# A change to a kernel

A Trainium2 kernel in raw Bass. Each change is traced through the code before it is run; then its result is given, and at the end why.

## The kernel

This version passes the check below. Parts that the changes do not touch are left out, as marked.

~~~python
import concourse.bass as bass
from concourse import mybir
from contextlib import ExitStack
def kernel_body(
    nc: bass.Bass,
    x: bass.AP,
    src: bass.AP,
    dst: bass.AP,
    edge_attr: bass.AP,
    edge_type: bass.AP,
    edge_weight: bass.AP,
    W1n: bass.AP,
    b1n: bass.AP,
    W2n: bass.AP,
    b2n: bass.AP,
    W1e: bass.AP,
    b1e: bass.AP,
    W2e: bass.AP,
    b2e: bass.AP,
    res_w: bass.AP,
    dp_scale: bass.AP,
    gamma: bass.AP,
# ... lines 23 to 27 left out
):
# ... lines 29 to 31 left out
    ALU = mybir.AluOpType
    ACT = mybir.ActivationFunctionType
    AX = mybir.AxisListType
    P = 128
    N, F = x.shape
    E, DE = edge_attr.shape
    R, B = w_comp.shape
    H = W1n.shape[1]
    SLOPE, EPS = 0.1, 1e-5
    assert F == 64 and H == P and DE * 4 == P and B == 4 and 2 * F == P
    NB = -(-N // P)
    PAIRS = NB // 2
    assert NB == 2 * PAIRS and PAIRS % 2 == 1
    J = 4
    ST = P * J
    FULL = E // ST
    TAIL_P = (E - FULL * ST) // J
    assert TAIL_P * J == E - FULL * ST and 0 < TAIL_P < P
    BODY = 10
    BODIES = FULL // BODY
    assert FULL == BODY * BODIES
    TILES = FULL + 1
    V = 2
    HALF = BODY // V
    TURN = 2 * HALF
    LAST = FULL // V
    LOOPS = LAST // TURN
    assert LAST * V == FULL and LAST == LOOPS * TURN + HALF and BODIES == 2 * LOOPS + 1
    CH, REST = 5, 3
    CHUNKS = (NB - REST) // CH + 1
    assert CH * (CHUNKS - 1) + REST == NB and REST <= CH and CH * F <= 512
    EARLY = 3
    MAIN_ROWS = (CHUNKS - 1) * CH * P
    LAST_P, LAST_R = divmod(N - MAIN_ROWS, REST)
    assert LAST_P < P and 0 < LAST_R and CHUNKS % 2 == 0
    RC = FULL // P
    R_REST = FULL - RC * P
    node_table = nc.dram_tensor("node_table", (NB * P, F), f32, kind="Internal").ap()
    rel_table = nc.dram_tensor("rel_table", (NB * P * R, F), f32, kind="Internal").ap()
    src_begin = src[0 : BODY * ST].rearrange("(s p j) -> p s j", p=P, j=J)
    weight_flat = edge_weight.rearrange("e o -> (e o)")
    attr_groups = edge_attr[0 : FULL * ST, :].rearrange("(g s p r) k -> g p s (r k)", s=HALF, p=P, r=V * J)
    attr_rest = edge_attr[FULL * ST : E, :].rearrange("(p j) k -> p (j k)", j=J)
    ctx = ExitStack()
    with ctx:
        def sb(name, shape, dt=f32):
            return ctx.enter_context(nc.sbuf_tensor(name, shape, dt))
        def pb(name, shape, dt=f32):
            return ctx.enter_context(nc.psum_tensor(name, shape, dt))
        def sem(name):
            return ctx.enter_context(nc.semaphore(name))
        x_sb = sb("x_sb", [P, NB, F])
        acc = sb("acc", [P, 2, (NB + 1) * P])
        work = sb("work", [P, NB * F])
# ... lines 86 to 100 left out
        assert at_w + 2 * CH <= NB * F - P
        DST, SRC, TYPE, WEIGHT = range(4)
        RCH = RC + 2
        raw_lists = acc[:, 1, 0 : 4 * RCH * ST].rearrange("p (n c e) -> p n c e", n=4, c=RCH)
        int_lists = acc[:, 1, 0 : 3 * RCH * ST].bitcast(i32).rearrange("p (n c e) -> p n c e", n=3, c=RCH)
        src_turned = acc[:, 1, 4 * RCH * ST : 4 * RCH * ST + TILES * J].bitcast(i32).rearrange("p (t j) -> p t j", j=J)
        at_terms = 4 * RCH * ST + TILES * J
        rel_terms = acc[0:F, 1, at_terms : at_terms + R * F].rearrange("p (r f) -> p r f", r=R)
        rel_rows = acc[:, 1, 0 : CH * R * F].rearrange("p (b q) -> p b q", b=CH)
        fresh = acc[:, 1, CH * R * F : CH * (R + 1) * F].rearrange("p (b f) -> p b f", b=CH)
        to_turn = acc[:, 1, CH * (R + 1) * F : CH * (R + 1) * F + CH * P]
        rows = sb("rows", [P, BODY, J, F])
        attr = sb("attr", [P, 2, HALF, V * J * DE])
        src_ix = sb("src_ix", [P, BODY, J], i32)
        rel = sb("rel", [P, TILES + 1, J])
        row_ix = sb("row_ix", [P, TILES, J], i32)
        enorm = sb("enorm", [P, TILES, J])
        x_pair = rows[:, 0, :, :].rearrange("p (k b) f -> p k (b f)", k=2)
        attrT = sb("attrT", [P, V * P])
        node_xT = [attrT[:, 0:P], rows[:, 1, 0:2, :].rearrange("p j f -> p (j f)")]
        low = sb("low", [P, 2, 2 * P])
        hid = sb("hid", [P, 2, 2 * P])
        low_pair = low[:, :, :].rearrange("p k n -> p (k n)")
        hid_pair = hid[:, :, :].rearrange("p k n -> p (k n)")
        rel_pairs = rel[:, :, :].rearrange("p (q t) j -> p q (t j)", t=V)
        ident = sb("ident", [P, P])
        fold = sb("fold", [P, F])
        iota_i = work_i[:, NB * F - P : NB * F]
# ... lines 129 to 170 left out
        var = norm_stats[:, 1, :]
        ps_T = pb("ps_T", [P, 512])
        ps_z = pb("ps_z", [P, 512])
        ps_o = [pb(f"ps_o{k}", [P, 512]) for k in range(2)]
# ... lines 175 to 178 left out
        iota_ps = ps_x[:, 2 * P : 3 * P]
        ps_xT = ps_T[:, V * P : (V + 1) * P]
        sums = [[[ps_agg0, ps_agg1], [ps_agg0, ps_agg1]], [[ps_agg0, ps_agg1], [ps_z, ps_T]]]
        ps_span = [ps_agg0, ps_agg1]
        ps_rel = [ps_fin, ps_agg0]
        centred = ps_fin[:, 0 : CH * F].rearrange("p (b f) -> p b f", f=F)
        inv_std = ps_fin[:, CH * F : CH * F + CH]
        node_z = [ps_z, ps_x]
        node_psT = [ps_T, ps_agg0]
        list_banks = [ps_o[0], ps_o[1], ps_z, ps_fin]
        s_hidden_const = sem("s_hidden_const")
# ... lines 190 to 229 left out
        s_out = sem("s_out")
        attr_loaded = [sem(f"attr_loaded{h}") for h in range(2)]
        src_first = sem("src_first")
        gathered = [[sem(f"gathered{l}_{u}") for u in range(BODY)] for l in range(2)]
        transposed = sem("transposed")
        attr_copied = sem("attr_copied")
        mm1_done = sem("mm1_done")
        low_ready = sem("low_ready")
        hid_ready = sem("hid_ready")
        mm2_done = sem("mm2_done")
        msg_ready = [[sem(f"msg_ready{l}_{v}") for v in range(V)] for l in range(2)]
        weights_staged = sem("weights_staged")
        rel_moved = [sem(f"rel_moved{l}") for l in range(2)]
        copies_begun = sem("copies_begun")
        norms_begun = sem("norms_begun")
        products_begun = sem("products_begun")
        loads_begun = sem("loads_begun")
        scattered = [[sem(f"scattered{l}_{v}") for v in range(V)] for l in range(2)]
        added = [[sem(f"added{l}_{v}") for v in range(V)] for l in range(2)]
        half_done = [sem(f"half_done{l}") for l in range(2)]
        x_onehot_ready = [sem(f"x_onehot_ready{l}") for l in range(2)]
        x_scattered = [sem(f"x_scattered{l}") for l in range(2)]
        x_added = [sem(f"x_added{l}") for l in range(2)]
        chunk_steps = sem("chunk_steps")
        var_ready = sem("var_ready")
        std_ready = sem("std_ready")
        root_tables = sem("root_tables")
        normed = [sem(f"normed{l}") for l in range(2)]
        fin_read = [sem(f"fin_read{l}") for l in range(2)]
        block_copied = [sem(f"block_copied{l}") for l in range(2)]
# ... lines 260 to 263 left out
        MM2_LEAD, SUM_LEAD, ADD_LEAD = 1, 2, [2, 3]
        def is_fixed(p):
            return isinstance(p, int)
        def pairs_of(halves):
            if is_fixed(halves) and halves >= BODIES:
                return LAST - HALF + EARLY if halves == BODIES else LAST + 1
            return halves * HALF
        def blocks_in(c):
            return REST if is_fixed(c) else CH
        def width(p):
            return 1 if is_fixed(p) and p == LAST else V
        def next_chunk(engine, done, limit, k, work_on):
            engine.reg_load(limit, final[0:1, bass.ds(k, 1)])
            with engine.If(engine.snap(done) < engine.snap(limit)):
                work_on(engine.snap(done, min_val=0, max_val=CHUNKS - 2))
                engine.reg_add(done, done, 1)
        def part_of_chunk(engine, done, limit, k, part, work_on):
            engine.reg_load(limit, final[0:1, bass.ds(k, 1)])
            with engine.If(engine.snap(done) < engine.snap(limit)):
                work_on(engine.snap(done, min_val=0, max_val=CHUNKS - 2), PARTS[part])
                if part == len(PARTS) - 1:
                    engine.reg_add(done, done, 1)
        def remaining_chunks(engine, done, limit, work_on):
            engine.reg_load(limit, final[0:1, BODIES + 1 : BODIES + 2])
            with engine.While(lambda: engine.snap(done) < engine.snap(limit)):
                work_on(engine.snap(done, min_val=0, max_val=CHUNKS - 2))
                engine.reg_add(done, done, 1)
            work_on(CHUNKS - 1)
        def along_partitions(a):
            return a.rearrange("(p o) -> p o", o=1)
        def to_all(a, n):
            return a.rearrange("(o f) -> o f", o=1).to_broadcast([P, n])
        HIDDEN_CONSTS = (
            (W1n_d[0:F, 0, :], W1n),
# ... lines 298 to 300 left out
        NODE_CONSTS = (
# ... lines 302 to 304 left out
        SCALE_CONSTS = (
# ... lines 306 to 309 left out
        EDGE_CONSTS = tuple(
            (W1e_d[(2 * pr + h) * DE : (2 * pr + h + 1) * DE, pr, h * F : h * F + F], W1e)
            for pr in range(2) for h in range(2)
        ) + (
# ... lines 314 to 316 left out
            (b1e_c[F:P, :], along_partitions(b1e)),
            (gamma_r[:], to_all(gamma, F)),
            (beta_r[:], to_all(beta, F)),
            (hbias_r[:], to_all(h_bias, F)),
            (basis[:], rel_basis.rearrange("b i o -> i b o")),
            (wcomp_r[:].rearrange("p r b -> p (r b)"), to_all(w_comp.rearrange("r b -> (r b)"), R * B)),
        )
        ZERO_PARTS = 12
        ZERO_PART = (NB + 1) * P // ZERO_PARTS
        ZERO_FIRST, CAST_FIRST, PARTS_AT, REL_W_FIRST = 2, 27, 12, 17
        SPANS_AT = (32, 33, 35, 36, 38, 39, 41, 42, 44, 45)
        NORM_AFTER = 1
        PARTS = ((0, 2), (2, 4), (4, CH))
        PART_AFTER = (2, 3, 4)
        FIRST = CH
        CUT = 6 * CH
        NODE_STORES = CHUNKS // 2 + 1
        TILE_GATHERS = 16 * J
        @block.sync
        def _(sp):
            x_main = x[0:MAIN_ROWS, :].rearrange("(c p b) f -> p c (b f)", p=P, b=CH)
            x_slots = x_sb[:, 0 : NB - REST, :].rearrange("p (c b) f -> p c (b f)", b=CH)
            in_first, in_main = FIRST // CH, CUT // CH
            sp.dma_start(x_slots[:, 0:in_first, :], x_main[:, 0:in_first, :]).then_inc(s_x_first, 16)
            sp.wait_ge(s_zero, 4)
# ... lines 342 to 351 left out
            ).then_inc(s_x_rest, 16)
            def load_list(n, a):
                o = raw_lists if n == WEIGHT else int_lists
                sp.dma_start(
                    o[:, n, 0:RC, :], a[0 : RC * P * ST].rearrange("(c p e) -> p c e", c=RC, p=P)
                ).then_inc(list_loaded[n], 16)
                sp.dma_start(
                    o[0:R_REST, n, RC, :], a[RC * P * ST : FULL * ST].rearrange("(p e) -> p e", e=ST)
                ).then_inc(list_loaded[n], 16)
                sp.dma_start(
                    o[0:1, n, RC + 1, 0 : TAIL_P * J], a[FULL * ST : E].rearrange("(o e) -> o e", o=1)
                ).then_inc(list_loaded[n], 16)
            def load_attr(h, g):
                sp.dma_start(attr[:, h, :, :], attr_groups[g]).then_inc(attr_loaded[h], 16)
            def load_attr_tail():
                sp.dma_start(attr[0:TAIL_P, 1, 0, 0 : J * DE], attr_rest).then_inc(attr_loaded[1], 16)
            done, limit = (sp.alloc_register(f"sp_{n}") for n in ("done", "limit"))
            rel_chunks = rel_table[0 : MAIN_ROWS * R].rearrange("(c p b r) f -> c p b (r f)", b=CH, p=P, r=R)
            rel_last = rel_table[MAIN_ROWS * R :].rearrange("(p b r) f -> p b (r f)", p=P, r=R)
            out_chunks = out[0:MAIN_ROWS, :].rearrange("(c p b) f -> c p b f", b=CH, p=P)
            def store_rel(c):
                parts = [(b, b + 1) for b in range(REST)] if is_fixed(c) else [(0, CH)]
                for lo, hi in parts:
                    sp.wait_ge(rel_staged, c * CH + hi)
                    sp.sem_inc(loads_begun, 1)
                    table = rel_last if is_fixed(c) else rel_chunks[c]
                    sp.dma_start(table[:, lo:hi, :], rel_rows[:, lo:hi, :]).then_inc(table2_ready, 16)
            def store_out(c):
                sp.wait_ge(normed[1], c + 1)
                if isinstance(c, int):
                    lo = c * CH
                    sp.dma_start(
                        out[MAIN_ROWS : N - LAST_R, :].rearrange("(p b) f -> p b f", b=REST), x_sb[0:LAST_P, lo:NB, :]
                    ).then_inc(s_out, 16)
                    sp.dma_start(
                        out[N - LAST_R : N, :].rearrange("(p b) f -> p b f", p=1),
                        x_sb[LAST_P : LAST_P + 1, lo : lo + LAST_R, :],
                    ).then_inc(s_out, 16)
                    return
                sp.dma_start(out_chunks[c], x_sb[:, bass.ds(c * CH, CH), :]).then_inc(s_out, 16)
            def layer0_loads():
                sp.reg_mov(done, 0)
                with sp.Fori(0, LOOPS - 1) as i:
                    for h in range(2):
                        sp.wait_ge(transposed, i * TURN + (h + 1) * HALF)
                        load_attr(h, i * 2 + (2 + h))
                        next_chunk(sp, done, limit, i * 2 + h, store_rel)
                sp.wait_ge(transposed, (BODIES - 2) * HALF)
                load_attr(0, BODIES - 1)
                next_chunk(sp, done, limit, BODIES - 3, store_rel)
                sp.wait_ge(transposed, (BODIES - 1) * HALF)
                load_attr_tail()
                next_chunk(sp, done, limit, BODIES - 2, store_rel)
            def layer1_stores():
                sp.reg_mov(done, 0)
                with sp.Fori(0, BODIES - 1) as i:
                    sp.wait_ge(added[1][1], i * HALF + (HALF + ADD_LEAD[1]))
                    next_chunk(sp, done, limit, i + 1, store_out)
            for o, a in SCALE_CONSTS:
                sp.dma_start(o, a).then_inc(s_scale_const, 16)
            for o, a in EDGE_CONSTS:
                sp.dma_start(o, a).then_inc(s_edge_const, 16)
            sp.dma_start(src_ix[:, :, :], src_begin).then_inc(src_first, 16)
            for h in range(2):
                load_attr(h, h)
            for n, a in enumerate((dst, src, edge_type, weight_flat)):
                load_list(n, a)
            sp.wait_ge(s_b2e, 1)
            for q in range(V * J):
                sp.dma_start(b2e_3[:, q * F : (q + 1) * F], b2e_parts[:, :, :]).then_inc(s_b2e3, 16)
            two = 2 * CH
            table_v = node_table[0 : MAIN_ROWS - CH * P, :].rearrange("(i c p b) f -> i p c (b f)", c=2, p=P, b=CH)
            with sp.Fori(0, CHUNKS // 2 - 1) as i:
                sp.wait_ge(node_out, i * CH + CH)
                sp.dma_start(
                    table_v[i], xt_all[:, bass.ds(i * two, two), :].rearrange("p (c b) f -> p c (b f)", c=2)
                ).then_inc(table_ready, 16)
# ... lines 429 to 443 left out
        def _(pool):
# ... lines 445 to 447 left out
            nc.gpsimd.memset(x_sb[:, NB - REST :, :], 0.0).then_inc(s_zero, 1)
            nc.gpsimd.memset(ident[:], 0.0).then_inc(s_pool, 1)
            nc.gpsimd.iota(iota_i, pattern=[[1, P]], base=0, channel_multiplier=0).then_inc(s_pool, 1)
            nc.gpsimd.memset(zero_c[:], 0.0).then_inc(s_pool, 1)
            pool.wait_ge(s_pool, 3)
            nc.gpsimd.affine_select(
                out=ident[:], in_=ident[:], compare_op=ALU.not_equal, fill=1.0, base=0,
                pattern=[[-1, P]], channel_multiplier=1,
            ).then_inc(s_pool, 1)
# ... lines 457 to 459 left out
            def stage(q):
                if q >= 2:
                    pool.wait_ge(node_T, q - 1)
                nc.gpsimd.tensor_copy(
                    x_pair[:, q % 2, :], x_sb[:, 2 * q : 2 * q + 2, :].rearrange("p b f -> p (b f)")
                ).then_inc(node_staged, 1)
            def zero(k):
                nc.gpsimd.memset(acc[:, 0, k * ZERO_PART : (k + 1) * ZERO_PART], 0.0).then_inc(acc_zeroed, 1)
            def cast(n, c):
                if c == 0:
                    pool.wait_ge(list_loaded[n], 16 * 3)
                rows_c, m = ((P, ST), (R_REST, ST), (1, TAIL_P * J))[max(0, c - RC + 1)]
                nc.gpsimd.tensor_copy(
                    raw_lists[0:rows_c, n, c, 0:m], int_lists[0:rows_c, n, c, 0:m]
                ).then_inc(dst_cast if n == DST else lists_cast, 1)
# ... lines 475 to 486 left out
            def gather(l, t):
# ... lines 488 to 490 left out
                else:
                    lists = src_ix if t < BODY else src_turned
                if l == 0 and t == 0:
                    pool.wait_ge(src_first, 16)
                if l == 0 and t == BODY:
                    pool.wait_ge(list_taken, 5)
                if t >= BODY:
                    pool.wait_ge(msg_ready[l][t % V], (t - BODY) // V + 1 + MSG_LEAD)
                n = P if t < FULL else TAIL_P
                for j in range(J):
                    nc.gpsimd.indirect_dma_start(
# ... lines 502 to 512 left out
        def _(act):
# ... lines 514 to 520 left out
            def node_copy(q, k):
                act.wait_ge(node_T, q + 1)
                nc.scalar.copy(node_xT[k], node_psT[k][:, 0:P]).then_inc(node_copied, 1)
            def node_lower(q, k):
                act.wait_ge(node_mm1, q + 1)
                nc.scalar.activation(
                    low[:, k, :], node_z[k][:, 0 : 2 * P], ACT.Identity, bias=b1n_low[:], scale=SLOPE
                ).then_inc(node_low, 1)
# ... lines 529 to 537 left out
            node_lower(PAIRS - 1, 0)
            act.wait_ge(s_edge_const, 16 * len(EDGE_CONSTS))
            nc.scalar.mul(b1e_low[:], b1e_c[:], SLOPE).then_inc(s_setup, 1)
            act.wait_ge(s_setup, 2)
            lead = act.alloc_register("act_lead")
            def count(p):
                return lead
            def edge_copy(p):
                w = width(p) * P
                act.wait_ge(transposed, p + 1 if is_fixed(p) else count(p))
                if width(p) == V:
                    nc.scalar.copy(
                        attrT[:, :].rearrange("k (t q c) -> k c t q", t=V, c=V),
                        ps_T[:, 0:w].rearrange("k (c t q) -> k c t q", t=V, c=V),
                    ).then_inc(attr_copied, 1)
                else:
                    nc.scalar.copy(attrT[:, 0:w], ps_T[:, 0:w]).then_inc(attr_copied, 1)
            def edge_lower(p):
                act.wait_ge(mm1_done, p + 1 + MM1_LEAD if is_fixed(p) else count(p))
                nc.scalar.activation(
                    low_pair, ps_z[:, :], ACT.Identity, bias=b1e_low[:], scale=SLOPE
                ).then_inc(low_ready, 1)
            def step(p):
                if not is_fixed(p):
                    edge_lower(p)
                    edge_copy(p)
                    act.reg_add(lead, lead, 1)
                    return
                if p + 2 <= LAST:
                    edge_lower(p + 2)
                if p + 3 <= LAST:
                    edge_copy(p + 3)
            def stage_weights(k, h, n):
                nc.scalar.copy(
                    ps_o[h][:, 0 : n * J],
                    enorm[:, bass.ds(k * BODY, n), :].rearrange("p t j -> p (t j)"),
                ).then_inc(weights_staged, 1)
            copied, rooted, limit = (act.alloc_register(f"act_{n}") for n in ("copied", "rooted", "limit"))
            tabled = act.alloc_register("act_tabled")
            def root(count, n):
                act.wait_ge(var_ready, count)
                of_blocks = var[:, 0:n]
                nc.scalar.activation(of_blocks, of_blocks, ACT.Sqrt, bias=eps_c[:], scale=1.0 / F).then_inc(std_ready, 1)
            def copy_blocks(l, c, halves):
                if isinstance(c, int):
                    return
                act.wait_ge(half_done[l], halves)
                act.wait_ge(added[l][1], pairs_of(halves) + ADD_LEAD[1])
                act.wait_ge(block_turned[l], c * CH + 1)
                nc.scalar.copy(
                    to_turn.rearrange("k (b p) -> k b p", b=CH),
                    acc[:, 0, bass.ds(c * (CH * P), CH * P)].rearrange("k (p b) -> k b p", b=CH),
                ).then_inc(block_copied[l], 1)
            def copy0(c, halves):
                copy_blocks(0, c, halves)
                if isinstance(c, int):
                    act.wait_ge(block_turned[0], c * CH + (REST + 1))
                else:
                    act.wait_ge(block_copied[0], c + 1)
                act.sem_inc(root_tables, 1)
                n = (REST + 1 if is_fixed(c) else CH) * P
                nc.scalar.copy(
                    acc[:, 0, bass.ds(c * (CH * P), n)], zero_c[:].to_broadcast([P, n])
                ).then_inc(chunk_zeroed, 1)
            def roots0(c):
                for norm in range(2):
                    root(c * 2 + (norm + 1), blocks_in(c))
            def finish1(c, halves):
                copy_blocks(1, c, halves)
                root(c + (2 * CHUNKS + 1), blocks_in(c))
            def rel_copies(c, part=None):
                lo, hi = part or (0, blocks_in(c))
                if lo == 0:
# ... lines 611 to 613 left out
                    act.wait_ge(table2_ready, c * 16)
                    act.sem_inc(copies_begun, 1)
                def turned(b):
                    act.wait_ge(x_turned, c * CH + (b + 1))
                    nc.scalar.copy(xT[:, b % 2, :], ps_xT[0:F, :]).then_inc(xT_ready, 1)
# ... lines 619 to 624 left out
            def finish0(c):
                copy0(c, BODIES + 1)
                roots0(c)
                rel_copies(c)
            act.wait_ge(s_pads, 2)
            for n, o in ((SRC, src_turned), (WEIGHT, enorm)):
                for c, bank in enumerate(list_banks):
# ... lines 632 to 634 left out
                    nc.scalar.copy(o[:, c * P : c * P + t, :], turned[:, 0:t, :]).then_inc(list_taken, 1)
                nc.scalar.copy(o[0:TAIL_P, FULL, :], turned[0:TAIL_P, t, :]).then_inc(list_taken, 1)
            act.reg_mov(tabled, 0)
            act.reg_mov(copied, 0)
# ... lines 639 to 646 left out
            def half_of_layer0(k, pairs):
                for u, p in enumerate(pairs):
                    step(p)
                    if u == NORM_AFTER:
                        next_chunk(act, rooted, limit, k, roots0)
                    if u in PART_AFTER:
                        part_of_chunk(act, tabled, limit, k, PART_AFTER.index(u), rel_copies)
# ... lines 654 to 674 left out
            def half_of_layer1(i, h):
                act.wait_ge(msg_ready[1][1], i * TURN + ((h + 1) * HALF + MSG_LEAD))
                k = i * 2 + (2 + h)
                stage_weights(k, h, 1 if is_fixed(k) and k == BODIES else BODY)
                next_chunk(act, copied, limit, i * 2 + (h + 1), lambda c: finish1(c, i * 2 + (h + 1)))
# ... lines 680 to 687 left out
        def _(dve):
            steps = [0]
            def link(ins):
                steps[0] += 1
                ins.then_inc(s_dve, 1)
                dve.wait_ge(s_dve, steps[0])
# ... lines 694 to 698 left out
            def node_hidden(q, k):
                dve.wait_ge(node_low, q + 1)
                nc.vector.scalar_tensor_tensor(
                    hid[:, k, :], node_z[k][:, 0 : 2 * P], b1n_c[:], low[:, k, :], ALU.add, ALU.max
                ).then_inc(node_hid, 1)
            def node_store(q, k):
                dve.wait_ge(node_mm2, q + 1)
                nc.vector.tensor_tensor(
                    xt_all[:, bass.ds(q * 2, 2), :],
                    ps_o[k][:, 0 : 2 * F].rearrange("p (b f) -> p b f", b=2),
                    b2n_r[:].rearrange("p (o f) -> p o f", o=1).to_broadcast([P, 2, F]),
                    ALU.add,
                ).then_inc(node_out, 1)
            def take_part(t):
                link(nc.vector.tensor_copy(b2e_parts[:, t, :], (b2e_res if t else b2e_f)[:]))
                if t == 2:
                    dve.sem_inc(s_b2e, 1)
            def take_rest(t):
                link(nc.vector.tensor_copy(b2e_up[:], b2e_parts[:, t, :]))
                link(nc.vector.tensor_tensor(b2e_res[:], (b2e_res if t else b2e_f)[:], b2e_up[:], ALU.subtract))
            def rel_term(b):
                if b == 0:
                    dve.wait_ge(s_edge_const, 16 * len(EDGE_CONSTS))
                link(nc.vector.tensor_tensor(
                    rel_terms if b else rel_w[:],
                    basis[:, b : b + 1, :].to_broadcast([F, R, F]),
                    wcomp_r[0:F, :, b : b + 1].to_broadcast([F, R, F]),
                    ALU.mult))
            def rel_add(b):
                link(nc.vector.tensor_tensor(rel_w[:], rel_w[:], rel_terms, ALU.add))
                if b == B - 1:
                    dve.sem_inc(rel_w_ready, 1)
            def span(v, c):
                if v == 0 and c == 0:
                    dve.wait_ge(dst_cast, RCH)
                rows_c, m = ((P, ST), (R_REST, ST), (1, TAIL_P * J))[max(0, c - RC + 1)]
                link(nc.vector.tensor_reduce(
                    spans[0:rows_c, c, v : v + 1], raw_lists[0:rows_c, DST, c, 0:m], axis=AX.X, op=(ALU.min, ALU.max)[v]))
# ... lines 737 to 776 left out
            def relative(o, turned, t, n):
                rows_p = o.shape[0]
                return nc.vector.tensor_tensor(
                    o, turned,
                    base[0:rows_p, t : t + n].rearrange("p (t o) -> p t o", o=1).to_broadcast([rows_p, n, J]),
                    ALU.subtract,
                )
# ... lines 784 to 817 left out
            def row_of(o, sources, types):
                return nc.vector.scalar_tensor_tensor(o, sources, float(R), types, ALU.mult, ALU.add)
# ... lines 820 to 835 left out
            def count(p, ahead, offset):
                return p + 1 + ahead + offset if is_fixed(p) else lead
            def span_of(p, r):
                dve.reg_load(
                    [further[r]] + window[r][0 : width(p)],
                    control[0:1, bass.ds(p, 1), 0 : 1 + width(p)].rearrange("p o v -> p (o v)"),
                )
            def one_hot(o, r, q):
                return nc.vector.tensor_tensor(
                    o,
                    iota_ps.rearrange("p (o n) -> p o n", o=1).to_broadcast([P, q, P]),
                    r.rearrange("p (j o) -> p j o", o=1).to_broadcast([P, q, P]),
                    ALU.is_equal,
                )
            def add_window(first, bank, at):
                for g in range(2):
                    f = slice(g * F, (g + 1) * F)
                    a = acc[f, 0, bass.ds(first, P)]
                    last = nc.vector.tensor_tensor(a, a, bank[f, at + g * P : at + (g + 1) * P], ALU.add)
                return last
            def window_of(r, t):
                return dve.snap(window[r][t], min_val=0, max_val=NB * P)
            def add_sums(l, p, u, v):
                dve.wait_ge(scattered[l][v], count(p, 0, SUM_LEAD))
                add_window(window_of(u % 2, v), sums[l][u % 2][v], 0).then_inc(added[l][v], 1)
# ... lines 861 to 885 left out
            def main_one_hot(p, r):
                q = width(p) * J
                of_pair = rel_pairs[:, bass.ds(p, 1), 0:q].rearrange("p o j -> p (o j)")
                one_hot(onehot[:, r, 0:q, :], of_pair, q)
            def edge_hidden(p):
                dve.wait_ge(low_ready, count(p, 0, 0))
                nc.vector.scalar_tensor_tensor(
                    hid_pair, ps_z[:, :], b1e_c[:], low_pair, ALU.add, ALU.max
                ).then_inc(hid_ready, 1)
# ... lines 895 to 927 left out
            def over_features(ap, n):
                return ap[:, 0:n].rearrange("p (b o) -> p b o", o=1).to_broadcast([P, n, F])
            def over_blocks(ap, n):
                return ap.rearrange("p (o f) -> p o f", o=1).to_broadcast([P, n, F])
            def in_chunk(c, l):
                taken = [0]
                def link_c(ins):
                    taken[0] += 1
                    ins.then_inc(chunk_steps, 1)
                    first = c * STEPS0 if l == 0 else c * STEPS1 + CHUNKS * STEPS0
                    dve.wait_ge(chunk_steps, first + taken[0])
                return link_c, taken
# ... lines 940 to 983 left out
            def last_step(l):
                dve.wait_ge(added[l][1], LAST + ADD_LEAD[1])
                add_sums(l, LAST, HALF, 0)
                dve.wait_ge(added[l][0], LAST + 1 + ADD_LEAD[0])
                dve.sem_inc(added[l][1], 1)
                extras(l, LAST, HALF % 2)
                dve.sem_inc(half_done[l], 1)
# ... lines 991 to 1021 left out
            def half(l, k, h, first, finish_chunk):
                for u in range(HALF):
                    (step0, step1)[l](first + u, h * HALF + u)
                    if u == NORM_AFTER:
                        next_chunk(dve, done, limit, k, finish_chunk)
                dve.sem_inc(half_done[l], 1)
            def layer(l, finish_chunk):
# ... lines 1029 to 1041 left out
                for u in range(HALF):
# ... lines 1043 to 1045 left out
                    if u == EARLY - 1:
                        dve.sem_inc(half_done[l], 1)
                        next_chunk(dve, done, limit, BODIES, finish_chunk)
                last_step(l)
# ... lines 1050 to 1055 left out
            layer(1, finish1)
        @block.tensor
        def _(pe):
            pe.wait_ge(s_pool, 5)
            def node_transpose(q, k):
                pe.wait_ge(node_staged, q + 1)
                nc.tensor.transpose(node_psT[k][:, 0:P], x_pair[:, k, :], ident[:]).then_inc(node_T, 1)
            def node_first(q, k):
                pe.wait_ge(node_copied, q + 1)
                for b in range(2):
                    last = nc.tensor.matmul(
                        node_z[k][:, b * P : (b + 1) * P], W1n_d[:, b, :], node_xT[k], start=True, stop=True
                    )
                last.then_inc(node_mm1, 1)
            def node_second(q, k):
                pe.wait_ge(node_hid, q + 1)
                for b in range(2):
                    last = nc.tensor.matmul(
                        ps_o[k][:, b * F : (b + 1) * F], hid[:, k, b * P : (b + 1) * P], W2n_s[:],
                        start=True, stop=True,
                    )
                last.then_inc(node_mm2, 1)
# ... lines 1078 to 1094 left out
            for v in range(2):
                for c in range(RCH):
                    rows_c = (P, R_REST, 1)[max(0, c - RC + 1)]
                    at = FULL if c == RCH - 1 else c * P
                    last = nc.tensor.matmul(
                        ps_span[v][:, at : at + rows_c],
                        spans[0:rows_c, c, v : v + 1].to_broadcast([rows_c, P]),
                        ident[0:rows_c, 0:rows_c], start=True, stop=True,
                    )
            last.then_inc(s_bcast, 1)
            def turn(n, c):
                bank, rows_c = list_banks[min(c, RC)], (P, R_REST, 1)[max(0, c - RC + 1)]
                m, at = (TAIL_P, R_REST) if c == RCH - 1 else (P, 0)
                by_column = raw_lists[0:rows_c, n, c, :].rearrange("p (e j) -> p e j", j=J)
                for j in range(J):
                    last = nc.tensor.transpose(
                        bank[0:m, j * P + at : j * P + at + rows_c], by_column[:, 0:m, j], ident[0:rows_c, 0:rows_c])
                return last
            def bank_free(n, c):
                if n == SRC:
                    pe.wait_ge(rel_taken, c + 1)
                elif n == TYPE:
                    pe.wait_ge(list_taken, c + 1 if c < RC else 5)
                elif n == WEIGHT:
                    pe.wait_ge(row_taken, c + 1)
            pe.wait_ge(node_out, PAIRS)
            for n in (DST, SRC, TYPE, WEIGHT):
                if n == WEIGHT:
                    pe.wait_ge(list_loaded[WEIGHT], 16 * 3)
                elif n != DST:
                    pe.wait_ge(lists_cast, RCH * n)
                for c in range(RC):
                    bank_free(n, c)
                    turn(n, c).then_inc(list_turned, 1)
                bank_free(n, RC)
                turn(n, RC)
                turn(n, RC + 1).then_inc(list_turned, 1)
            further, left, x_done, lead = (pe.alloc_register(f"pe_{n}") for n in ("further", "left", "x_done", "lead"))
            def count(p, offset):
                return p + 1 + offset if is_fixed(p) else lead
            def attr_transpose(p, u, turns):
                if u % HALF == 0:
                    pe.wait_ge(attr_loaded[u // HALF % 2], (turns + 1) * 16)
                for t in range(width(p)):
                    last = nc.tensor.transpose(
                        ps_T[:, t * P : (t + 1) * P], attr[:, u // HALF % 2, u % HALF, t * P : (t + 1) * P], ident[:])
                last.then_inc(transposed, 1)
            def edge_first(p):
                w = width(p) * P
                pe.wait_ge(attr_copied, count(p, 0))
                for pr in range(2):
                    last = nc.tensor.matmul(
                        ps_z[:, pr * V * P : pr * V * P + w], W1e_d[:, pr, :], attrT[:, 0:w], start=True, stop=True
                    )
                last.then_inc(mm1_done, 1)
            def edge_second(p, u):
                w, bank = width(p), ps_o[u % 2]
                pe.wait_ge(hid_ready, count(p, HID_LEAD))
                nc.tensor.matmul(
                    bank[:, 0 : w * J * F], ones_3[:], b2e_3[:, 0 : w * J * F], start=True, stop=False,
                    skip_group_check=True,
                )
                for t in range(w):
                    for pr in range(2):
                        at, z = (t * 2 + pr) * P, (pr * V + t) * P
                        last = nc.tensor.matmul(
                            bank[:, at : at + P], hid_pair[:, z : z + P], W2e_d[:],
                            start=False, stop=(t == w - 1 and pr == 1), skip_group_check=True,
                        )
                last.then_inc(mm2_done, 1)
            def sum_by_target(data, hot, bank):
                for jj in range(2):
                    last = nc.tensor.matmul(
                        bank[:, 0 : 2 * P], data[:, 2 * jj : 2 * jj + 2, :], hot[:, 2 * jj : 2 * jj + 2, :],
                        start=(jj == 0), stop=(jj == 1),
                    )
                return last
            def scatter(l, p, r):
                pe.reg_load(further, control[0:1, bass.ds(p, 1), 0:1].rearrange("p o v -> p (o v)"))
                for t in range(width(p)):
                    pe.wait_ge(msg_ready[l][t], count(p, MSG_LEAD))
                    of_tile = slice(t * J, (t + 1) * J)
                    sum_by_target(msg[:, r, of_tile, :], onehot[:, r, of_tile, :], sums[l][r][t]).then_inc(
                        scattered[l][t], 1)
                with pe.While(lambda: pe.snap(further) > 0):
                    pe.reg_load(left, control[0:1, bass.ds(p, 1), 3:4].rearrange("p o v -> p (o v)"))
                    pe.reg_sub(further, further, left)
                    for t in range(width(p)):
                        if t:
                            pe.reg_mov(left, further)
# ... lines 1185 to 1192 left out
            def step0(p, u, i):
                scatter(0, p, u % 2)
                if not is_fixed(p) or p + 2 <= LAST:
                    edge_second(p + 2, u)
                if not is_fixed(p) or p + 3 <= LAST:
                    edge_first(p + 3)
                if not is_fixed(p) or p + 4 <= LAST:
                    attr_transpose(p + 4, (u + 4) % TURN, i + (u + 4) // TURN)
                if not is_fixed(p):
                    pe.reg_add(lead, lead, 1)
            done, limit, tabled = (pe.alloc_register(f"pe_{n}") for n in ("done", "limit", "tabled"))
            def finish(l, c):
# ... lines 1205 to 1210 left out
                for b in range(blocks_in(c)):
                    if isinstance(c, int):
                        block = acc[:, 0, MAIN_ROWS : MAIN_ROWS + REST * P].rearrange("k (p b) -> k b p", b=REST)[:, b, :]
                    else:
                        block = to_turn[:, b * P : (b + 1) * P]
                    nc.tensor.matmul(
                        ps_fin[:, b * F : (b + 1) * F], block, fold[:], start=True, stop=True,
                    ).then_inc(block_turned[l], 1)
            def finish0(c):
                finish(0, c)
            def finish1(c):
                finish(1, c)
            def rel_products(c, pairs, part=None):
                lo, hi = part or (0, blocks_in(c))
                pe.wait_ge(added[0][0], pairs + ADD_LEAD[0])
                pe.wait_ge(normed[0], c + 1)
                pe.sem_inc(products_begun, 1)
                def turned(b):
                    nc.tensor.matmul(
                        ps_xT[0:F, :], fresh[:, b, :], ident[:], start=True, stop=True,
                    ).then_inc(x_turned, 1)
# ... lines 1232 to 1242 left out
            def finish_whole0(c):
                finish0(c)
                rel_products(c, LAST + 1)
# ... lines 1246 to 1266 left out
            def half0(k, h, i, first):
                for u in range(HALF):
                    step0(first + u, h * HALF + u, i)
                    if u in PART_AFTER:
                        part_of_chunk(
                            pe, tabled, limit, k, PART_AFTER.index(u), lambda c, part: rel_products(c, first + (u + 1), part))
# ... lines 1273 to 1291 left out
            def half1(h, first):
                for u in range(HALF):
                    scatter(1, first + u, (h * HALF + u) % 2)
                    if not is_fixed(first):
                        pe.reg_add(lead, lead, 1)
                    if is_fixed(first) and u == EARLY - 1:
                        next_chunk(pe, done, limit, BODIES, finish1)
# ... lines 1299 to 1305 left out
_INS = ['x', 'src', 'dst', 'edge_attr_32', 'edge_type_8', 'edge_weight1', 'L0_gnn_W1n', 'L0_gnn_b1n', 'L0_gnn_W2n',
        'L0_gnn_b2n', 'L0_gnn_W1e', 'L0_gnn_b1e', 'L0_gnn_W2e', 'L0_gnn_b2e', 'L0_gnn_res_w', 'L0_gnn_dp_scale',
        'L0_gnn_gamma', 'L0_gnn_beta', 'L1_gnn_weight', 'L1_gnn_w_comp', 'L1_gnn_h_bias']
_OUTS = [((12500, 64), 'float32')]
def kernel(**inputs):
# ... lines 1311 to 1316 left out
    for name in _INS:
        a = _np.ascontiguousarray(inputs[name])
        arrays[f"in_{name}_dram"] = a
        args.append(nc.dram_tensor(f"in_{name}_dram", a.shape, _mybir.dt.from_np(a.dtype), kind="ExternalInput").ap())
    for i, (shape, dtype) in enumerate(_OUTS):
        dt = _mybir.dt.from_np(_np.dtype(dtype))
        args.append(nc.dram_tensor(f"out_{i}_dram", shape, dt, kind="ExternalOutput").ap())
# ... lines 1324 to 1328 left out
~~~

## The check

Each version is built for the chip and then run in the instruction-level simulator with its race detector on. The run must end, and the outputs must be finite and agree with the reference within bounds. A version can fail by a data race, a semaphore race, a deadlock, NaN or inf, wrong values, a read of memory that it has not written, or a refusal by the build. The simulator fills memory that was never written with NaN and refuses most reads of bytes that still belong to an earlier tile.

## Change 1, to the kernel above

~~~diff
--- before.py
+++ after.py
@@ -70,7 +70,11 @@
     rel_table = nc.dram_tensor("rel_table", (NB * P * R, F), f32, kind="Internal").ap()
     src_begin = src[0 : BODY * ST].rearrange("(s p j) -> p s j", p=P, j=J)
     weight_flat = edge_weight.rearrange("e o -> (e o)")
-    attr_groups = edge_attr[0 : FULL * ST, :].rearrange("(g s p r) k -> g p s (r k)", s=HALF, p=P, r=V * J)
+    QUADS, QH = HALF, P // 2
+    attr_turns = edge_attr[0 : LOOPS * TURN * V * ST, :].rearrange("(i s p r) k -> i p s (r k)", s=QUADS, p=P, r=2 * V * J)
+    attr_end = edge_attr[LOOPS * TURN * V * ST : FULL * ST, :]
+    attr_quads = attr_end[0 : 4 * V * ST, :].rearrange("(s p r) k -> p s (r k)", s=2, p=P)
+    attr_pair = attr_end[4 * V * ST :, :].rearrange("(p r) k -> p (r k)", p=QH)
     attr_rest = edge_attr[FULL * ST : E, :].rearrange("(p j) k -> p (j k)", j=J)
     ctx = ExitStack()
     with ctx:
@@ -110,7 +114,7 @@
         fresh = acc[:, 1, CH * R * F : CH * (R + 1) * F].rearrange("p (b f) -> p b f", b=CH)
         to_turn = acc[:, 1, CH * (R + 1) * F : CH * (R + 1) * F + CH * P]
         rows = sb("rows", [P, BODY, J, F])
-        attr = sb("attr", [P, 2, HALF, V * J * DE])
+        attr = sb("attr", [P, QUADS, 2 * V * J * DE])
         src_ix = sb("src_ix", [P, BODY, J], i32)
         rel = sb("rel", [P, TILES + 1, J])
         row_ix = sb("row_ix", [P, TILES, J], i32)
@@ -244,6 +248,8 @@
         norms_begun = sem("norms_begun")
         products_begun = sem("products_begun")
         loads_begun = sem("loads_begun")
+        turns_begun = sem("turns_begun")
+        attr_end_loaded = sem("attr_end_loaded")
         scattered = [[sem(f"scattered{l}_{v}") for v in range(V)] for l in range(2)]
         added = [[sem(f"added{l}_{v}") for v in range(V)] for l in range(2)]
         half_done = [sem(f"half_done{l}") for l in range(2)]
@@ -326,6 +332,7 @@
         ZERO_FIRST, CAST_FIRST, PARTS_AT, REL_W_FIRST = 2, 27, 12, 17
         SPANS_AT = (32, 33, 35, 36, 38, 39, 41, 42, 44, 45)
         NORM_AFTER = 1
+        FIRST_QUADS = 3
         PARTS = ((0, 2), (2, 4), (4, CH))
         PART_AFTER = (2, 3, 4)
         FIRST = CH
@@ -361,10 +368,14 @@
                 sp.dma_start(
                     o[0:1, n, RC + 1, 0 : TAIL_P * J], a[FULL * ST : E].rearrange("(o e) -> o e", o=1)
                 ).then_inc(list_loaded[n], 16)
-            def load_attr(h, g):
-                sp.dma_start(attr[:, h, :, :], attr_groups[g]).then_inc(attr_loaded[h], 16)
+            def load_attr(h, i):
+                quads = (slice(0, FIRST_QUADS), slice(FIRST_QUADS, QUADS))[h]
+                sp.dma_start(attr[:, quads, :], attr_turns[i][:, quads, :]).then_inc(attr_loaded[h], 16)
+            def load_attr_end():
+                sp.dma_start(attr[:, 0:2, :], attr_quads).then_inc(attr_loaded[0], 16)
+                sp.dma_start(attr[0:QH, 2, :], attr_pair).then_inc(attr_end_loaded, 16)
             def load_attr_tail():
-                sp.dma_start(attr[0:TAIL_P, 1, 0, 0 : J * DE], attr_rest).then_inc(attr_loaded[1], 16)
+                sp.dma_start(attr[0:TAIL_P, FIRST_QUADS, 0 : J * DE], attr_rest).then_inc(attr_end_loaded, 16)
             done, limit = (sp.alloc_register(f"sp_{n}") for n in ("done", "limit"))
             rel_chunks = rel_table[0 : MAIN_ROWS * R].rearrange("(c p b r) f -> c p b (r f)", b=CH, p=P, r=R)
             rel_last = rel_table[MAIN_ROWS * R :].rearrange("(p b r) f -> p b (r f)", p=P, r=R)
@@ -391,15 +402,16 @@
                 sp.dma_start(out_chunks[c], x_sb[:, bass.ds(c * CH, CH), :]).then_inc(s_out, 16)
             def layer0_loads():
                 sp.reg_mov(done, 0)
+                freed = (2 * FIRST_QUADS, TURN)
                 with sp.Fori(0, LOOPS - 1) as i:
                     for h in range(2):
-                        sp.wait_ge(transposed, i * TURN + (h + 1) * HALF)
-                        load_attr(h, i * 2 + (2 + h))
+                        sp.wait_ge(transposed, i * TURN + freed[h])
+                        load_attr(h, i + 1)
                         next_chunk(sp, done, limit, i * 2 + h, store_rel)
-                sp.wait_ge(transposed, (BODIES - 2) * HALF)
-                load_attr(0, BODIES - 1)
+                sp.wait_ge(transposed, (LOOPS - 1) * TURN + freed[0])
+                load_attr_end()
                 next_chunk(sp, done, limit, BODIES - 3, store_rel)
-                sp.wait_ge(transposed, (BODIES - 1) * HALF)
+                sp.wait_ge(transposed, LOOPS * TURN)
                 load_attr_tail()
                 next_chunk(sp, done, limit, BODIES - 2, store_rel)
             def layer1_stores():
@@ -413,7 +425,7 @@
                 sp.dma_start(o, a).then_inc(s_edge_const, 16)
             sp.dma_start(src_ix[:, :, :], src_begin).then_inc(src_first, 16)
             for h in range(2):
-                load_attr(h, h)
+                load_attr(h, 0)
             for n, a in enumerate((dst, src, edge_type, weight_flat)):
                 load_list(n, a)
             sp.wait_ge(s_b2e, 1)
@@ -547,8 +559,8 @@
                 act.wait_ge(transposed, p + 1 if is_fixed(p) else count(p))
                 if width(p) == V:
                     nc.scalar.copy(
-                        attrT[:, :].rearrange("k (t q c) -> k c t q", t=V, c=V),
-                        ps_T[:, 0:w].rearrange("k (c t q) -> k c t q", t=V, c=V),
+                        attrT[:, :].rearrange("k (t q c) -> k c t q", t=V, c=2 * V),
+                        ps_T[:, 0:w].rearrange("k (c t q) -> k c t q", t=V, c=2 * V),
                     ).then_inc(attr_copied, 1)
                 else:
                     nc.scalar.copy(attrT[:, 0:w], ps_T[:, 0:w]).then_inc(attr_copied, 1)
@@ -1133,11 +1145,21 @@
             def count(p, offset):
                 return p + 1 + offset if is_fixed(p) else lead
             def attr_transpose(p, u, turns):
-                if u % HALF == 0:
-                    pe.wait_ge(attr_loaded[u // HALF % 2], (turns + 1) * 16)
-                for t in range(width(p)):
+                if is_fixed(p) and p == LAST:
+                    nc.tensor.transpose(ps_T[:, 0:P], attr[:, FIRST_QUADS, 0:P], ident[:]).then_inc(transposed, 1)
+                    return
+                if u == 0:
+                    pe.wait_ge(attr_loaded[0], (turns + 1) * 16)
+                    pe.sem_inc(turns_begun, 1)
+                elif is_fixed(p) and p == LAST - 1:
+                    pe.wait_ge(attr_end_loaded, 2 * 16)
+                elif u == 2 * FIRST_QUADS:
+                    pe.wait_ge(attr_loaded[1], (turns + 1) * 16)
+                    pe.sem_inc(turns_begun, 1)
+                of_pair = slice(u % 2 * QH, (u % 2 + 1) * QH)
+                for g in range(2 * V):
                     last = nc.tensor.transpose(
-                        ps_T[:, t * P : (t + 1) * P], attr[:, u // HALF % 2, u % HALF, t * P : (t + 1) * P], ident[:])
+                        ps_T[:, g * QH : (g + 1) * QH], attr[of_pair, u // 2, g * P : (g + 1) * P], ident[of_pair, of_pair])
                 last.then_inc(transposed, 1)
             def edge_first(p):
                 w = width(p) * P
~~~

### Trace

1. The hunks, in order.
 - DRAM views: `attr_groups` becomes `attr_turns`, `attr_quads` and `attr_pair`. `attr_rest` is unchanged.
 - `attr` goes from `[P, 2, HALF, V*J*DE]` to `[P, QUADS, 2*V*J*DE]`.
 - New semaphores `turns_begun` and `attr_end_loaded`; new constant `FIRST_QUADS = 3`.
 - `load_attr`, `load_attr_end` and `load_attr_tail` use new slots and semaphores.
 - `layer0_loads` waits on `transposed` with new values; the first loads use index 0.
 - `edge_copy` permutes with `c=2 * V`.
 - `attr_transpose` makes four transposes with K = 64, and waits at new places.

2. Sizes. J=4, ST=512, V=2, HALF=5, TURN=10, DE=32. Old `attr` is 2*5*256 = 2560 floats per partition. The new one is 5*512 = 2560, so there is no growth. E is not printed. LAST = 10*LOOPS + 5 holds symbolically, and `list_banks` indexed by `min(c, RC)` suggests RC=3. E = 200000 would fit with FULL=390, LOOPS=19, LAST=195, BODIES=39, and these serve as trial numbers. Two more semaphores join a set whose printed part is under a hundred. The Trainium skill's overview gives 256, and the omitted declarations span about forty lines.

3. DRAM shapes. `attr_turns` covers 19*10*2*512 = 194560 edges, and s*p*r = 5*128*16 = 10240, so i = 19 exactly. `attr_end` has 5*1024 = 5120 edges. `attr_quads` takes 4096 = 2*128*16, and `attr_pair` takes 1024 = 64*16. These totals hold for any LOOPS. The loop's largest index is i+1 = 18, inside 19. Slicing after a runtime index has the form that `store_rel` uses on `rel_chunks[c]`.

4. Are the edges still in the right columns? One quad has 2048 edges, 16 per partition, so partitions 0..63 are its even pair and 64..127 its odd pair. In pair u, local partition p' and group g hold edges p'*16 + g*4 + j. The transpose puts them in PSUM column g*64 + p'. Tile = p'//32, and position in the tile = (p'%32)*4 + g. The copy reads `(c t q)` with c=4, t=2, q=32: column c*64 + t*32 + q. It writes `(t q c)`: t*128 + q*4 + c. With c=g, t=p'//32, q=p'%32 this is exact. Sample: edge 530 of a pair is p'=33, g=0, j=2; PSUM column 33 goes to attrT column 128+4 = 132. The target is tile 1, (530-512)//4 = 4. It agrees, and all 256 columns are written.

5. Is the transpose legal? Output is `[128, 64]`, input `[64, 128]`, identity `ident[of_pair, of_pair]`, a 64x64 diagonal block and hence an identity. Input and identity both start at partition 0 or at 64. The tensor engine page of the Trainium skill allows row starts of 0/32/64/96. The output starts at partition 0, and 4*64 fp32 columns are 1 KiB, inside `ps_T`. `ident` is covered by `pe.wait_ge(s_pool, 5)`.

6. Do different row tiles now write one bank at once? The skill's PSUM page warns of exactly that. Even pairs use rows 0..63 and odd pairs 64..127, both into `ps_T`. All four transposes of one pair share a row half. Between two pairs `step0` runs `edge_first(p + 3)` before `attr_transpose(p + 4)`, with `pe.wait_ge(attr_copied, ...)`; that copy itself waited on `transposed`. So an earlier pair's transposes are complete before the other row half starts. `ps_xT` products have K = 128 and thus span both halves. The prologue is left out, but with just one 256-column area it has to be drained between pairs as well. Columns `ps_T[:, 0:256]` are the same as before, and `ps_xT` at 256..383 stays untouched.

7. Slots and reads for turn i. `attr_loaded[0]` covers quads 0..2, pairs 0..5. `attr_loaded[1]` covers quads 3..4, pairs 6..9. PE waits at u=0 and at u == 2*FIRST_QUADS = 6, so pair 5 reads quad 2 under the first wait and pair 6 reads quad 3 under the second. Overwrites: `load_attr(0, i+1)` waits `transposed` >= 10i+6, i.e. pairs 0..5 done; `load_attr(1, i+1)` waits 10i+10. Matmuls complete in program order by the skill, so the increment on the last transpose covers the other three.

8. Semaphore counts. `attr_loaded[0]`: first load 16; i = 0..17 raise it to 304; `load_attr_end` gives 320. Pair 190 is turned with i=18, u=6: (6+4)//10 = 1, turns = 19, wait 320. Correct. `attr_loaded[1]` ends at 304; pair 196 does not exist, and pair 186 waits (18+1)*16 = 304. Can two loads be in flight on one of these semaphores? Load i+1 needs `transposed` past pairs that PE turned only after waiting for load i, so no.

9. `attr_end_loaded` is shared by two DMAs in flight, which the DMA page warns about for partial counts. Its only wait is `2 * 16`, the full sum of both, so it means that both landed. Pair 194 comes from step 190 with u=4: quad 2, partitions 0..63, exactly what `attr_pair` fills. Pairs 190..193 use quads 0 and 1 under 320. The `elif` order matters only for u=4, where no other wait applies.

10. Pair 195 returns before any wait. PE reaches it in step 191, after pair 194's wait in step 190 on the same in-order queue. It reads all 128 partitions of quad 3, columns 0..127; partitions from TAIL_P up hold finite attributes of the last whole turn. Its plain copy of 128 columns suits the single full transpose. The tail load waits `LOOPS * TURN` = 190, by when quad 3's reads are over.

11. Does requiring the tail one pair earlier close a cycle? PE halts in step 190 until SP issues the tail. SP first needs 186, then `next_chunk(..., BODIES - 3, store_rel)`, then 190. Pair 189 is turned in step 185, so both counts arrive. The chunk work for that k ends with the third part, at u=4 of a half. Were it in the final half, it would follow step 194, and the old kernel, needing the tail in step 191, would already stall. So it falls by step 189, before the new wait. ACT's fixed `step(189)`, if of that form, needs `edge_copy(192)`, already turned. `layer` and `rel_products` are partly left out, so this rests on the printed ordering.

12. The same for the other loads. Pair 10(i+1) is still needed at step 10i+6; its load now needs 10i+6 transposed, reached in step 10i+1. Pair 10(i+1)+6 is needed at step 10i+12, after a load possible since step 10i+5. The latest need has moved later than before. No wait exists on `turns_begun`; its increments can block nothing and race with no wait.

13. Other operands. The copy has three free dimensions with fp32 on both sides, and ACT may read PSUM. DMA destinations step partitions in dim 0 only. `attrT` reuse is governed by the unchanged `mm1_done` wait in `edge_lower`, ahead of the next `edge_copy`.

14. Weighing: no fault found. The riskiest new access is pair 194's read of quad 2 together with the unwaited tail read; `pe.wait_ge(attr_end_loaded, 2 * 16)` closes both. The remaining doubt is the omitted prologue and the chunk schedule around the earlier tail wait. The forecast is that the version passes.

Verdict before the run: it passes the check (chance of passing: 87 in 100).

### Result

The version passed the check. It also gave the right result on a Trainium2 chip.

## Why change 1 passed

A near version failed with a semaphore race:

~~~text
SemaphoreRace: PE (I-18121) waits for semaphore $146 attr_loaded1 >= 304, which can be met by SP (I-184) (incremented it to 304) and also by SP (I-218) (incremented it to 320): on hardware the wait may pass after either.
~~~

From that version to this one:

~~~diff
--- before.py
+++ after.py
@@ -250,4 +250,5 @@
         loads_begun = sem("loads_begun")
         turns_begun = sem("turns_begun")
+        attr_end_loaded = sem("attr_end_loaded")
         scattered = [[sem(f"scattered{l}_{v}") for v in range(V)] for l in range(2)]
         added = [[sem(f"added{l}_{v}") for v in range(V)] for l in range(2)]
@@ -373,7 +374,7 @@
             def load_attr_end():
                 sp.dma_start(attr[:, 0:2, :], attr_quads).then_inc(attr_loaded[0], 16)
-                sp.dma_start(attr[0:QH, 2, :], attr_pair).then_inc(attr_loaded[1], 16)
+                sp.dma_start(attr[0:QH, 2, :], attr_pair).then_inc(attr_end_loaded, 16)
             def load_attr_tail():
-                sp.dma_start(attr[0:TAIL_P, FIRST_QUADS, 0 : J * DE], attr_rest).then_inc(attr_loaded[1], 16)
+                sp.dma_start(attr[0:TAIL_P, FIRST_QUADS, 0 : J * DE], attr_rest).then_inc(attr_end_loaded, 16)
             done, limit = (sp.alloc_register(f"sp_{n}") for n in ("done", "limit"))
             rel_chunks = rel_table[0 : MAIN_ROWS * R].rearrange("(c p b r) f -> c p b (r f)", b=CH, p=P, r=R)
@@ -1152,5 +1153,5 @@
                     pe.sem_inc(turns_begun, 1)
                 elif is_fixed(p) and p == LAST - 1:
-                    pe.wait_ge(attr_loaded[1], (LOOPS + 2) * 16)
+                    pe.wait_ge(attr_end_loaded, 2 * 16)
                 elif u == 2 * FIRST_QUADS:
                     pe.wait_ge(attr_loaded[1], (turns + 1) * 16)
~~~

The easiest place to break is the end of layer 0. There `load_attr_end` starts once `transposed` reaches `(LOOPS - 1) * TURN + freed[0]`, which is 186 with LOOPS = 19. At that point PE may still be at pair 186, waiting on `attr_loaded[1]` for 304. The `h = 1` load that brings it to 304 is issued after `transposed` reaches 180 and may still be in flight.

In the near version `attr_pair` also incremented `attr_loaded[1]`, to 320. Nothing orders it behind the landing of the earlier load. The message says so: `attr_loaded1 >= 304` can be met by the increment to 304 and by the one to 320.

The passing version gives `attr_pair` and `attr_rest` their own `attr_end_loaded`. Its sole wait is `pe.wait_ge(attr_end_loaded, 2 * 16)`, the full sum of both loads, so their order does not matter. `attr_loaded[1]` now ends at 304, and each of its loads is issued only after PE has waited for the one before.

The deciding rule comes from the message: a wait must not be reachable by an increment that it did not count and that is ordered neither after the wait nor after the increments that it counted. The DMA page of the Trainium skill supports it, since two DMAs in flight on one semaphore can fill a count early. The near version on a chip: not run.

The trace in hindsight. The forecast was right. Steps 8 and 9 decided it: no two loads are in flight on one `attr_loaded` semaphore, and `2 * 16` is the sum of both loads on `attr_end_loaded`. Recounted: `attr_loaded[0]` ends at 320, `attr_loaded[1]` at 304, and the near version's wait was (19 + 2) * 16 = 336. The 304 and 320 in the message fit the trial value LOOPS = 19 of step 2, taken there as a guess. Step 6 guessed at the left-out prologue, and step 11 at the left-out chunk schedule and the form of ACT's fixed steps. The simulator pass settles both doubts for that run; the right result on the chip was reported separately.

To carry over. When an edit changes when a buffer part is reloaded, check for each DMA load whether it can be issued while an earlier load on the same semaphore is still awaited and may not have landed. If so, it needs its own semaphore, a wait for the full sum of both, or to be issued only after the wait for the earlier load.
